# A change to a kernel

A Trainium2 kernel in raw Bass. Each change is traced through the code before it is run; then its result is given, and at the end why.

## The inputs

From the reference program:

~~~python
kernel_name = 'mk_early_fusion_d2_tok_img256_r4_4976a1'
~~~

The reference program's inputs, by name, type and shape:

~~~text
x: float32 [4, 64, 128, 64]
txt: float32 [4, 77, 64]
L0_tok_W: float32 [64, 1152]
L0_attn_pre_g: float32 [64]
L0_attn_pre_b: float32 [64]
L0_attn_post_g: float32 [64]
L0_attn_post_b: float32 [64]
L0_attn_norm_w: float32 [2, 64]
L0_attn_inproj_w: float32 [2, 512, 64]
L0_attn_conv_w: float32 [2, 256, 1, 4]
L0_attn_conv_b: float32 [2, 256]
L0_attn_xproj_w: float32 [2, 48, 256]
L0_attn_dtproj_w: float32 [2, 256, 16]
L0_attn_dtproj_b: float32 [2, 256]
L0_attn_A_log: float32 [2, 256, 16]
L0_attn_D_param: float32 [2, 256]
L0_attn_outproj_w: float32 [2, 64, 256]
L0_attn_normf_w: float32 [64]
L0_ffn_gamma: float32 [64]
L0_ffn_beta: float32 [64]
L0_ffn_Wr: float32 [64, 8]
L0_ffn_br: float32 [8]
L0_ffn_W1: float32 [8, 64, 128]
L0_ffn_b1: float32 [8, 128]
L0_ffn_W2: float32 [8, 128, 64]
L0_ffn_b2: float32 [8, 64]
L1_attn_A: float32 [64]
L1_attn_Bv: float32 [64]
L1_attn_C: float32 [64, 48]
L1_attn_M: float32 [48, 8, 1]
L1_attn_M_phi_plus: float32 [24, 64, 64]
L1_attn_M_phi_minus: float32 [24, 64, 64]
L1_ffn_router_w1: float32 [64, 32]
L1_ffn_router_b1: float32 [32]
L1_ffn_router_w2: float32 [32, 6]
L1_ffn_router_b2: float32 [6]
L1_ffn_expert_w1: float32 [6, 64, 64]
L1_ffn_expert_b1: float32 [6, 64]
L1_ffn_expert_w2: float32 [6, 64, 64]
L1_ffn_expert_b2: float32 [6, 64]
L1_ffn_expert_w3: float32 [6, 64, 64]
L1_ffn_expert_b3: float32 [6, 64]
~~~

## The kernel

This version passes the check below. Parts that the changes do not touch are left out, as marked.

~~~python
import concourse.bass as bass
import concourse.mybir as mybir
import numpy as np
from contextlib import ExitStack
BATCH, CH, TIME, VARS = 4, 64, 128, 64
TXT = 77
PATCH, STRIDE = 16, 8
NPATCH = (TIME + STRIDE - PATCH) // STRIDE + 1
FREQ = PATCH // 2 + 1
F = 64
TOK = VARS * NPATCH + TXT
CHK = 3
TC = TOK // CHK
PAIRCOLS = 2 * TOK
TILES = -(-PAIRCOLS // 128)
PADCOLS = TILES * 128
EPS = 1e-5
D, NS, R, KC = 256, 16, 16, 4
LAYERS = 2
SLOTS = BATCH * CHK
SW = TC + 4
E0, HID0 = 8, 128
SS, KF, KX = 64, 24, 8
CL = 8
NCH = -(-TOK // CL)
AW = CL - 1 + NCH * CL + 1
E1N, RH = 6, 32
XW = (TIME + STRIDE) // 2 * VARS
UW = 2 * TC
BIG = 1e30
SERIES_BELOW = 1.0 / 64
PD = 12
SKIP_AT = 7
POOL_GATE_AT = 5
PE_PIECE_AT, ACT_PIECE_AT, DVE_PIECE_AT = (1, 3, 5), (2, 4, 6, 8, 11), (7, 14, 18, 24, 26, 28)
V_PREG, V_PREB, V_POSTG, V_POSTB, V_NFW, V_G0, V_B0, V_RB1, V_A, V_BV = range(10)
M_CB, M_DTB, M_D, M_NW, M_A = 0, 2, 4, 6, 7
MCOLS = M_A + 2 * NS
W_U, W_G, W_X, W_DT, W_O, W_C = 0, 512, 768, 1024, 1280, 1664
W_SIZE = W_C + MCOLS + 1
V_EPS, V_EPS2 = 10, 11
V_SIZE = 12
C_SIZE = 416 + V_SIZE
E0_SIZE, E1_SIZE, ATT_SIZE = 2728, 3365, 400
def fusion_program(nc, t):
    fp32, bf16 = mybir.dt.float32, mybir.dt.bfloat16
    ALU, ACT, AX = mybir.AluOpType, mybir.ActivationFunctionType, mybir.AxisListType
    ds = bass.ds
    ctx = ExitStack()
    with ctx:
        def sb(name, shape, dt=fp32):
            return ctx.enter_context(nc.sbuf_tensor(name, shape, dt))
        def sem(name):
            return ctx.enter_context(nc.semaphore(name))
        H = sb("H", [128, PAIRCOLS])
        Z = sb("Z", [128, PADCOLS])
        big1 = sb("big1", [128, (2 * SLOTS + 1) * UW])
        X = big1[:, 0:BATCH * XW].rearrange("p (b m) -> p b m", b=BATCH)
        U = big1[:, 0:(SLOTS + 1) * UW]
        SG = big1[:, (SLOTS + 1) * UW:]
        QB = big1[:, 0:2 * F * SS].rearrange("p (s q e) -> p s q e", s=SS, q=2)
        ZS = big1[:, 2 * F * SS:(2 * F + NCH) * SS].rearrange("p (c s) -> p c s", s=SS)
        big2 = sb("big2", [128, NCH * 128])
        HB = big2[:, 0:2 * NS * TC].rearrange("p (j t) -> p j t", j=2 * NS)
        cut = [2 * NS * TC]
        def scan_buffer(n):
            cut[0] += n
            return big2[:, cut[0] - n:cut[0]]
# ... lines 69 to 72 left out
        bcs = [scan_buffer(184).bitcast(bf16)[:, 0:TC] for _ in range(2)]
        dt_ = [scan_buffer(UW) for _ in range(2)]
        dtu = [scan_buffer(UW), sb("dtu1", [128, UW])[:, :]]
        SH = big2[:, :].rearrange("p (b s c) -> p b s c", b=2, s=SS)
        ZT = big2[:, :].rearrange("p (b g m) -> p b g m", b=2, m=128)
        hn2 = sb("hn2", [128, max(SLOTS * SW, BATCH * AW)])
        LG = hn2[:, 0:AW * BATCH].rearrange("p (q b w) -> p q b w", q=2, b=2)
# ... lines 80 to 85 left out
        xdt = nb[:, 3 * TC:3 * TC + UW]
        spl = nb[:, 6 * TC:6 * TC + UW]
        res = nb[:, 5 * TC:6 * TC]
        prod[3], dbu[3] = nb[:, 2 * TC:3 * TC], nb[:, 8 * TC:9 * TC]
        cst = sb("cst", [128, C_SIZE])
        ident, center, mean = (cst[:, 128 * i:128 * i + 128] for i in range(3))
        selc, vec = cst[:, 384:416], cst[:, 416:416 + V_SIZE]
# ... lines 93 to 95 left out
        sel = sb("sel", [128, 32], bf16)
        mw = [sb(f"mw{l}", [128, W_SIZE]) for l in range(LAYERS)]
        psum = ctx.enter_context(nc.psum_tensor("psum", [128, 4096], fp32))
        e0 = big1[:, 0:E0_SIZE]
        w1z = big1[:, 0:2048].rearrange("p (e q h) -> p e q h", e=E0, q=2)
# ... lines 101 to 109 left out
        wtb = big2[:, 11008:11008 + PADCOLS // 2].bitcast(bf16)
# ... lines 111 to 131 left out
        def wu(l):
            return mw[l][:, W_U:W_U + 512].rearrange("p (k d) -> p k d", k=2)
        def wx(l):
            return mw[l][:, W_X:W_X + 256].rearrange("p (k m) -> p k m", k=2)
        def wo(l, half, par):
            at = W_O + 192 * half + 64 * (1 - par)
            return mw[l][:, at:at + 128]
        def bank(i, n=TC):
            return psum[:, 512 * i:512 * i + n]
        def col(l, i):
            return mw[l][:, W_C + i:W_C + i + 1]
# ... lines 143 to 153 left out
        a_exp, scaled, zsq, shifted, mats_ready, tap_step, sp_exp, sp_ln = (
            sem(n) for n in ("a_exp", "scaled", "zsq", "shifted", "mats_ready", "tap_step",
                             "sp_exp", "sp_ln"))
        spare = sem("spare")
        e0_loaded, e1_loaded, att_loaded = sem("e0_loaded"), sem("e1_loaded"), sem("att_loaded")
        logits, wtok_ready, wt_mm, wt_copied, wt_cast = (sem(n) for n in (
            "logits", "wtok_ready", "wt_mm", "wt_copied", "wt_cast"))
        wt_split, r_step, r_exp, wtok_zero = (sem(n) for n in (
            "wt_split", "r_step", "r_exp", "wtok_zero"))
        h1_ready, gelu_done, wrep, hs_done, e_out, h_e0 = (sem(n) for n in (
            "h1_ready", "gelu_done", "wrep", "hs_done", "e_out", "h_e0"))
# ... lines 165 to 176 left out
        T_SMALL = 1500
# ... lines 178 to 180 left out
        proj_ready, silu_done = sem("proj_ready"), sem("silu_done")
        outp_ready, z_updated = sem("outp_ready"), sem("z_updated")
        pre_mm, pre_act, bc_cast, pre_dve = sem("pre_mm"), sem("pre_act"), sem("bc_cast"), sem("pre_dve")
# ... lines 184 to 187 left out
        CR_SCAN, CR_DBU, CR_HC, CR_YACC, CR_CC, CR_YOUT = 4, 4, 4, 4, 2, 3
        SETUP = 16 * 6
# ... lines 190 to 209 left out
        def scan_pool(pool, l):
            with pool.Fori(0, 2) as bp:
                for si in range(6):
                    s = 6 * bp + si
                    S = 12 * l + s
# ... lines 215 to 230 left out
        def _(pool):
            nc.gpsimd.memset(hn2[:, :], 0.0).then_inc(zeroed, 1)
            nc.gpsimd.memset(Z[:, PAIRCOLS:], 0.0).then_inc(zeroed, 1)
            for l in range(LAYERS):
                scan_pool(pool, l)
            pool.wait_ge(z_updated, 15)
            nc.gpsimd.memset(wtok, 0.0).then_inc(wtok_zero, 1)
            nc.gpsimd.memset(hn2[:, 0:BATCH * AW], 0.0).then_inc(lg_zero, 1)
            pool.wait_ge(h_e0, 8)
            nc.gpsimd.memset(big1[:, 0:2 * F * SS], 0.0).then_inc(qb_zero, 1)
            pool.wait_ge(h_att, 22)
            nc.gpsimd.memset(wtok, 0.0).then_inc(wtok_zero, 1)
# ... lines 243 to 256 left out
        def rms_pe(pe, l):
            use = 1 + l
            with pe.Fori(0, 2) as bp:
# ... lines 260 to 264 left out
                for c in range(3):
                    pe.wait_ge(tap_step, 32 * l + 16 * bp + (4, 10, 16)[c])
                    for par in range(2):
                        slot = 6 * bp + 3 * par + c
                        for w in range(4):
                            i = 8 * c + 4 * par + w
                            pe.wait_ge(silu_done, 48 * l + 24 * bp + i + 1)
                            half, steps = w % 2, (2 if w < 2 else 1)
                            for k in range(steps):
                                wt = (wu(l)[:, k, 128 * half:128 * half + 128] if w < 2 else
                                      mw[l][:, W_G + 128 * half:W_G + 128 * half + 128])
                                last = nc.tensor.matmul(bank(6 + w % 2), wt,
                                                        hn2[:, ds(slot * SW + 3 - 2 * k, TC)],
                                                        start=(k == 0), stop=(k == steps - 1))
                            last.then_inc(proj_ready, 1)
        def pre_pe(pe, l, slot, piece):
            p = 13 * l + slot
            if piece == 0:
                pe.wait_ge(pre_act, 3 * p + 1)
                for k in range(2):
                    last = nc.tensor.matmul(bank(7), wx(l)[:, k, :],
                                            U[:, ds(slot * UW + k * TC, TC)],
                                            start=(k == 0), stop=(k == 1))
            else:
                pe.wait_ge(pre_act, 3 * p + piece + 1)
                if piece == 1:
                    pe.wait_ge(bc_cast, p + 1)
                last = nc.tensor.matmul(
                    bank(7), mw[l][:, W_DT + 128 * (piece - 1):W_DT + 128 * piece], ssmf,
                    start=True, stop=True)
            last.then_inc(pre_mm, 1)
        def rep_b(pe, l, s, n, q):
            S = 12 * l + s
            pe.wait_ge(dbu_done, 32 * S + 2 * n - 2 + CR_DBU)
            if n == 0 or n == NS:
                pe.wait_ge(pre_dve, PD * (13 * l + s + (n // NS)) + 4)
            q = (q + n // NS) % 2
            nc.tensor.matmul(bank(2 + n % 2), sel[:, n % NS:n % NS + 1].broadcast_to([128, 128]),
                             bcs[q], start=True, stop=True).then_inc(brep, 1)
        def rep_c(pe, l, s, n, q):
            pe.wait_ge(ccopied, 193 * l + 16 * s + n + CR_CC)
            q = (q + n // NS) % 2
            m = NS + n % NS
            nc.tensor.matmul(bank(4), sel[:, m:m + 1].broadcast_to([128, 128]),
                             bcs[q], start=True, stop=True).then_inc(crep, 1)
        def scan_pe(pe, l):
            pe.wait_ge(silu_done, 48 * (l + 1) + 2)
            for piece in range(3):
                pre_pe(pe, l, 0, piece)
            rep_b(pe, l, 0, 0, 0)
            rep_c(pe, l, 0, 0, 0)
            rep_b(pe, l, 0, 1, 0)
            with pe.Fori(0, 2) as bp:
                for si in range(6):
                    s, q = 6 * bp + si, si % 2
                    S = 12 * l + s
                    for n in range(NS):
                        rep_c(pe, l, s, n + 1, q)
                        rep_b(pe, l, s, n + 2, q)
                        if n in PE_PIECE_AT:
                            pre_pe(pe, l, s + 1, PE_PIECE_AT.index(n))
                        for half in range(2):
                            j = 2 * n + half
                            pe.wait_ge(hc_done, 32 * S + j + 1 + CR_HC)
                            if n == 0:
                                pe.wait_ge(y_out, 2 * S + half - 1 + CR_YOUT)
                            nc.tensor.matmul(bank(half), ident, prod[j % 4], start=(n == 0),
                                             stop=(n == NS - 1)).then_inc(y_acc, 1)
                            if n == SKIP_AT:
                                nc.tensor.matmul(bank(half), diag[:, half, :],
                                                 U[:, ds(s * UW + half * TC, TC)], start=False,
                                                 stop=False)
        def out_pe(pe, l):
            pe.wait_ge(gated, 13 * (l + 1) + 1)
            pe.wait_ge(da_ready, 388 * (l + 1))
            with pe.Fori(0, 2) as bp:
                for c in range(3):
                    pe.wait_ge(z_updated, 6 * l + 3 * bp + c - 2 + 3)
                    for i in range(4):
                        par, half = i // 2, i % 2
# ... lines 345 to 349 left out
        def spread_pe(pe, use):
            pe.wait_ge(wtok_ready, use + 1)
            for g in range(TILES):
                last = nc.tensor.matmul(psum[:, 512 + 128 * g:640 + 128 * g], wtok[:, g, :], ident,
                                        start=True, stop=True, skip_group_check=True)
            last.then_inc(wt_mm, 1)
        def experts0_pe(pe):
            pe.wait_ge(wt_split, 4)
            with pe.Fori(0, 3) as kk:
                for r in range(2):
# ... lines 360 to 362 left out
                    nc.tensor.matmul(bank(4 + r), b2bd, wtf[:, cols], start=True, stop=False,
                                     skip_group_check=True)
                    def down(u):
                        pe.wait_ge(hs_done, 16 * k + u + 1 + 4)
                        par = u % 2
                        nc.tensor.matmul(psum[64 * par:64 * par + 64,
                                              512 * (4 + r):512 * (4 + r) + TC],
                                         w2s[:, u // 2, :], hsc[u % 4], start=False, stop=u >= 14,
                                         skip_group_check=True).then_inc(e_out, 1)
                    for u in range(16):
                        e, par = u // 2, u % 2
                        pe.wait_ge(gelu_done, 16 * k + u - 1 + 2)
                        nc.tensor.matmul(bank(u % 2), w1z[:, e, par, :], Z[:, cols], start=True,
                                         stop=True).then_inc(h1_ready, 1)
                        pe.wait_ge(hs_done, 16 * k + u - 1 + 4)
                        i = 8 * par + e
                        nc.tensor.matmul(bank(2 + u % 2), sel[:, i:i + 1].broadcast_to([128, 128]),
                                         wtb[:, cols], start=True, stop=True).then_inc(wrep, 1)
                        if u >= 2:
                            down(u - 2)
                    down(14)
                    down(15)
        def experts1_pe(pe):
            pe.wait_ge(wt_split, 8)
            pe.wait_ge(sel2_ready, 1)
            with pe.Fori(0, 3) as kk:
                for r in range(2):
                    k = 2 * kk + r
                    cols = ds(k * TC, TC)
                    pe.wait_ge(h_e1, k + 1)
                    nc.tensor.matmul(bank(6 + r), b3bd, wtf[:, cols], start=True, stop=False)
                    def second(e):
                        pe.wait_ge(a1_done, 6 * k + e + 1 + 2)
                        pe.wait_ge(a2_done, 6 * k + e - 1 + 2)
                        nc.tensor.matmul(bank(2 + e % 2), w123[:, 1, e, :], hid[e % 2], start=True,
                                         stop=True).then_inc(l2_ready, 1)
                        pe.wait_ge(hs1_done, 6 * k + e - 1 + 2)
                        nc.tensor.matmul(bank(4 + e % 2), sel2[:, e, :], wtb[:, cols], start=True,
                                         stop=True).then_inc(wrep1, 1)
                    def third(e):
                        pe.wait_ge(hs1_done, 6 * k + e + 1 + 2)
                        nc.tensor.matmul(bank(6 + r), w123[:, 2, e, :], hsc[2 + e % 2], start=False,
                                         stop=e == E1N - 1).then_inc(e1_out, 1)
                    for e in range(E1N + 2):
                        if e < E1N:
                            pe.wait_ge(a1_done, 6 * k + e - 1 + 2)
                            nc.tensor.matmul(bank(e % 2), w123[:, 0, e, :], Z[:, cols], start=True,
                                             stop=True).then_inc(l1_ready, 1)
                        if 1 <= e <= E1N:
                            second(e - 1)
                        if e >= 2:
                            third(e - 2)
# ... lines 415 to 425 left out
            def q_group(g):
                if g >= 4:
                    pe.wait_ge(q_even, g - 3)
                    pe.wait_ge(q_odd, g - 3)
                for e in range(8):
                    for q in range(2):
                        at = 512 * (2 + g % 4) + SS * e
                        last = nc.tensor.matmul(psum[64 * q:64 * q + 64, at:at + SS],
                                                mv[:, 8 * g + e, :], ct, start=True, stop=True,
                                                skip_group_check=True)
                last.then_inc(q_mm, 1)
# ... lines 437 to 498 left out
            def token_outputs(bp):
                pe.wait_ge(zt_copied, 18 * (bp + 1))
                for g in range(NCH // 2):
                    at = 512 * (2 + 3 * bp) + 16 * g
                    last = nc.tensor.matmul(psum[:, at:at + 16], ZT[:, bp, g, :], apair,
                                            start=True, stop=True, skip_group_check=True)
                last.then_inc(f_out, 1)
# ... lines 506 to 591 left out
        def root_act(act, g, c, scale, bias):
            act.wait_ge(var_ready, g + c + 1)
            nc.scalar.activation(lnv[c], bank(3 + c), ACT.Ln, bias=col_eps(bias),
                                 scale=scale).then_inc(ln_done, 1)
            act.wait_ge(ln_done, g + c + 1)
            nc.scalar.activation(rstd[c], lnv[c], ACT.Exp, scale=-0.5).then_inc(rstd_ready, 1)
        def col_eps(v):
            return vec[:, V_EPS:V_EPS + 1] if v == EPS else vec[:, V_EPS2:V_EPS2 + 1]
        def norm_act(act, cn, rn, scale, bias):
            with act.Fori(0, 2) as bp:
                for c in range(3):
                    act.wait_ge(centered, 6 * cn + 3 * bp + c + 1)
                    nc.scalar.activation(sq[c], bank(c), ACT.Square).then_inc(squared, 1)
                for c in range(3):
                    root_act(act, 6 * rn + 3 * bp, c, scale, bias)
        def rms_act(act, l):
            use = 1 + l
            with act.Fori(0, 2) as bp:
# ... lines 610 to 612 left out
                for c in range(3):
                    for par in range(2):
                        slot = 6 * bp + 3 * par + c
                        for w in range(4):
                            i = 8 * c + 4 * par + w
                            half = w % 2
                            act.wait_ge(proj_ready, 48 * l + 24 * bp + i + 1)
                            dst = (U if w < 2 else SG)[:, ds(slot * UW + half * TC, TC)]
                            if w < 2:
                                nc.scalar.activation(dst, bank(6 + w % 2), ACT.Silu,
                                                     bias=col(l, M_CB + half)).then_inc(silu_done, 1)
                            else:
                                nc.scalar.activation(dst, bank(6 + w % 2),
                                                     ACT.Silu).then_inc(silu_done, 1)
                nc.scalar.preload_act_table_set("natural_log_exp_and_others")
        def pre_act_piece(act, l, slot, q, piece):
            p = 13 * l + slot
            if piece == 0:
                act.wait_ge(pre_mm, 3 * p + 1)
                nc.scalar.activation(ssmf, bank(7), ACT.Identity).then_inc(pre_act, 1)
                nc.scalar.activation(bcs[q], bank(7), ACT.Identity).then_inc(bc_cast, 1)
            elif piece < 3:
                act.wait_ge(pre_mm, 3 * p + piece + 1)
                half = piece - 1
                nc.scalar.activation(xdt[:, half * TC:(half + 1) * TC], bank(7), ACT.Identity,
                                     bias=col(l, M_DTB + half)).then_inc(pre_act, 1)
            elif piece == 3:
                act.wait_ge(pre_dve, PD * p + 5)
                nc.scalar.activation(spl, spl, ACT.Exp).then_inc(sp_exp, 1)
            else:
                act.wait_ge(pre_dve, PD * p + 9)
                nc.scalar.activation(spl, spl, ACT.Ln, bias=1.0).then_inc(sp_ln, 1)
        def decay(act, l, s, j, q):
            S = 12 * l + s
            n, half = j // 2, j % 2
            act.wait_ge(scanned, 32 * S + 2 * l + j - 1 + CR_SCAN)
            nc.scalar.activation(bank(5 + j % 2), dt_[q][:, half * TC:(half + 1) * TC], ACT.Exp,
                                 scale=col(l, M_A + half * NS + n)).then_inc(da_ready, 1)
        def copy_c(act, l, s, n):
            act.wait_ge(crep, 193 * l + 16 * s + n + 1)
            act.wait_ge(hc_done, 32 * (12 * l + s) + 2 * n - 2 + CR_HC)
            nc.scalar.activation(csb[n % 2], bank(4), ACT.Identity).then_inc(ccopied, 1)
        def scan_act(act, l):
            for piece in range(5):
                pre_act_piece(act, l, 0, 0, piece)
            act.wait_ge(pre_dve, PD * 13 * l + 11)
            for j in range(4):
                decay(act, l, 0, j, 0)
                if j == 1:
                    copy_c(act, l, 0, 0)
            with act.Fori(0, 2) as bp:
                for si in range(6):
                    s, q = 6 * bp + si, si % 2
                    S = 12 * l + s
                    for n in range(1, NS):
                        if n > 1:
                            decay(act, l, s, 2 * n, q)
                        copy_c(act, l, s, n)
                        if n > 1:
                            decay(act, l, s, 2 * n + 1, q)
                        if n in ACT_PIECE_AT:
                            pre_act_piece(act, l, s + 1, 1 - q, ACT_PIECE_AT.index(n))
                    act.wait_ge(pre_dve, PD * (13 * l + s + 1) + 11)
                    for j in range(2):
                        decay(act, l, s + 1, j, 1 - q)
                    copy_c(act, l, s + 1, 0)
                    for half in range(2):
                        act.wait_ge(y_acc, 32 * S + 31 + half + CR_YACC)
                        act.wait_ge(gated, 13 * l + s + 2)
                        nc.scalar.activation(y1[:, half * TC:(half + 1) * TC], bank(half),
                                             ACT.Identity).then_inc(y_out, 1)
                        decay(act, l, s + 1, 2 + half, 1 - q)
        def top2_act(act, use):
            act.wait_ge(r_step, t["r_top"][use])
            d = rt[:, T_SMALL + 36 * 4:T_SMALL + 36 * 5]
            nc.scalar.activation(d, d, ACT.Exp).then_inc(r_exp, 1)
        def spread_act(act, use):
            act.wait_ge(wt_mm, use + 1)
            nc.scalar.activation(wtf, psum[:, 512:512 + PADCOLS], ACT.Identity).then_inc(
                wt_copied, 1)
            nc.scalar.activation(wtb, psum[:, 512:512 + PADCOLS], ACT.Identity).then_inc(wt_cast, 1)
        def filter_act(act):
            act.wait_ge(qb_zero, 1)
            def q_even_group(g):
                act.wait_ge(q_mm, g + 1)
                nc.scalar.activation(QB[0:64, :, 0, 8 * g:8 * g + 8], psum[
                    0:64, 512 * (2 + g % 4):512 * (3 + g % 4)].rearrange("p (e s) -> p s e", e=8),
                    ACT.Identity).then_inc(q_even, 1)
            for g in range(8):
                q_even_group(g)
# ... lines 703 to 824 left out
        def rms_dve(dve, l, then):
# ... lines 826 to 835 left out
            with dve.Fori(0, 2) as bp:
# ... lines 837 to 841 left out
                for c in range(3):
                    dve.wait_ge(rstd_ready, g + c + 1)
                    for par in range(2):
# ... lines 845 to 847 left out
                        if c > 0:
                            dve.wait_ge(tap_step, at)
                            nc.vector.tensor_copy(
                                hn2[:, ds(slot * SW + 1, 3)],
                                hn2[:, ds((slot - 1) * SW + TC + 1, 3)]).then_inc(tap_step, 1)
                            dve.wait_ge(tap_step, at + 1)
                        for tap in range(2):
                            nc.vector.tensor_tensor(
# ... lines 856 to 858 left out
        def pre_dve_piece(dve, l, slot, q, piece):
            p = 13 * l + slot
            b = bcs[q]
            lo, hi = slice(64, 128), slice(96, 128)
            if piece == 0:
                dve.wait_ge(bc_cast, p + 1)
                dve.wait_ge(pre_act, 3 * p + 2)
                nc.vector.tensor_tensor(res[lo], ssmf[lo], b[lo], ALU.subtract).then_inc(pre_dve, 1)
                dve.wait_ge(pre_dve, PD * p + 1)
                nc.vector.tensor_copy(b[lo], res[lo]).then_inc(pre_dve, 1)
                dve.wait_ge(pre_dve, PD * p + 2)
                nc.vector.tensor_tensor(res[hi], res[hi], b[hi], ALU.subtract).then_inc(pre_dve, 1)
                dve.wait_ge(pre_dve, PD * p + 3)
                nc.vector.tensor_copy(b[hi], res[hi]).then_inc(pre_dve, 1)
            elif piece == 1:
                dve.wait_ge(pre_act, 3 * p + 4)
                nc.vector.tensor_scalar(spl, xdt, 40.0, None, ALU.min).then_inc(pre_dve, 1)
            elif piece == 2:
                dve.wait_ge(sp_exp, p + 1)
                tmp = dtu[q]
                nc.vector.tensor_scalar(tmp, spl, 1.0 / 3.0, -0.5, ALU.mult,
                                        ALU.add).then_inc(pre_dve, 1)
                dve.wait_ge(pre_dve, PD * p + 6)
                nc.vector.tensor_tensor(tmp, tmp, spl, ALU.mult).then_inc(pre_dve, 1)
                dve.wait_ge(pre_dve, PD * p + 7)
                nc.vector.scalar_tensor_tensor(dt_[q], tmp, 1.0, spl, ALU.add,
                                               ALU.mult).then_inc(pre_dve, 1)
                dve.wait_ge(pre_dve, PD * p + 8)
                nc.vector.tensor_scalar(tmp, spl, SERIES_BELOW, None, ALU.is_ge).then_inc(pre_dve, 1)
            elif piece == 3:
                dve.wait_ge(sp_ln, p + 1)
                nc.vector.tensor_tensor(spl, spl, xdt, ALU.max).then_inc(pre_dve, 1)
            elif piece == 4:
                nc.vector.copy_predicated(dt_[q], dtu[q].bitcast(mybir.dt.int32),
                                          spl).then_inc(pre_dve, 1)
            else:
                dve.wait_ge(pre_dve, PD * p + 11)
                nc.vector.tensor_tensor(dtu[q], dt_[q], U[:, ds(slot * UW, UW)],
                                        ALU.mult).then_inc(pre_dve, 1)
        def drive(dve, l, s, j, q):
            S = 12 * l + s
            n, half = j // 2, j % 2
            dve.wait_ge(brep, 194 * l + 16 * s + n + 1)
            dve.wait_ge(scanned, 32 * S + 2 * l + j - 3 + CR_SCAN)
            if j == 0:
                dve.wait_ge(pre_dve, PD * (13 * l + s) + 12)
            nc.vector.tensor_tensor(dbu[j % 4],
                                    dtu[q][:, half * TC:(half + 1) * TC], bank(2 + n % 2),
                                    ALU.mult).then_inc(dbu_done, 1)
        def scan_dve(dve, l):
            dve.wait_ge(silu_done, 48 * (l + 1) + 2)
            for piece in range(6):
                if piece == 4:
                    dve.wait_ge(pre_dve, PD * 13 * l + 10)
                    nc.vector.memset(ringc[:, 31:32], 0.0).then_inc(spare, 1)
                pre_dve_piece(dve, l, 0, 0, piece)
            with dve.Fori(0, 2) as bp:
                for si in range(6):
                    s, q, first = 6 * bp + si, si % 2, si % 3 == 0
                    S = 12 * l + s
                    drive(dve, l, s, 0, q)
                    for j in range(2 * NS):
                        if j == DVE_PIECE_AT[4]:
                            dve.wait_ge(pre_dve, PD * (13 * l + s + 1) + 10)
                        if j + 1 < 2 * NS:
                            drive(dve, l, s, j + 1, q)
                        dve.wait_ge(da_ready, 388 * l + 32 * s + j + 1)
                        dve.wait_ge(dbu_done, 32 * S + j + 1 + CR_DBU)
                        nc.vector.tensor_tensor_scan(
                            HB[:, j, :], bank(5 + j % 2), dbu[j % 4],
                            0.0 if first else HB[:, j, TC - 1:TC], ALU.mult,
                            ALU.add).then_inc(scanned, 1)
                        if j in DVE_PIECE_AT:
                            pre_dve_piece(dve, l, s + 1, 1 - q, DVE_PIECE_AT.index(j))
            dve.wait_ge(da_ready, 388 * l + 386)
            nc.vector.memset(ringc[:, 30:31], 0.0).then_inc(scanned, 2)
        def out_dve(dve, l):
            with dve.Fori(0, 2) as bp:
                for c in range(3):
                    dve.wait_ge(outp_ready, 6 * l + 3 * bp + c + 1)
                    z = Z[:, ds(bp * TOK + c * TC, TC)]
                    nc.vector.tensor_tensor(z, z, bank(c), ALU.add).then_inc(z_updated, 1)
        r_count = [0]
        def route_dve(dve, use, n, br, idx):
            G = 2 * TILES
            def then(ins):
                r_count[0] += 1
                ins.then_inc(r_step, 1)
                dve.wait_ge(r_step, r_count[0])
            def wide(i):
                return rt[:, 288 * i:288 * i + G * n].rearrange("p (g e) -> p g e", e=n)
            def small(i):
                return rt[:, T_SMALL + 36 * i:T_SMALL + 36 * i + 36]
            def spread(v):
                return v.unsqueeze(2).broadcast_to([128, G, n])
# ... lines 954 to 965 left out
            def first(src, m, oh):
                then(nc.vector.tensor_reduce(small(m), src, AX.X, ALU.max))
                then(nc.vector.tensor_tensor(eq, src, spread(small(m)), ALU.is_equal))
                then(nc.vector.tensor_tensor(eq, eq, row(idx), ALU.mult))
                then(nc.vector.tensor_reduce(small(3), eq, AX.X, ALU.max))
                then(nc.vector.tensor_tensor(oh, eq, spread(small(3)), ALU.is_equal))
# ... lines 972 to 1000 left out
            def then(ins):
                n[0] += 1
                ins.then_inc(a_step, 1)
                dve.wait_ge(a_step, n[0])
# ... lines 1005 to 1020 left out
        def filter_dve(dve):
# ... lines 1022 to 1057 left out
            for i in range(CL):
                n = NCH if i < TOK - CL * (NCH - 1) else NCH - 1
                dve.wait_ge(taps_mm, i + 1)
                for bp in range(2):
                    at = bp * TOK + i
                    h = H[:, at:at + CL * (n - 1) + 1:CL]
                    nc.vector.tensor_tensor(h, h, psum[:, 512 * (4 + i % 2) + NCH * bp:
                                                       512 * (4 + i % 2) + NCH * bp + n],
                                            ALU.add).then_inc(h_att, 1)
            for bp in range(2):
                for g in range(18):
# ... lines 1069 to 1074 left out
                for c in range(3):
                    n = min(512, TOK - 512 * c)
                    h = H[:, bp * TOK + 512 * c:bp * TOK + 512 * c + n]
                    nc.vector.tensor_tensor(h, h, bank(2 + 3 * bp + c, n),
                                            ALU.add).then_inc(h_att, 1)
        @block.vector
        def _(dve):
            steps = [0]
            def then(ins):
                steps[0] += 1
                ins.then_inc(dve_step, 1)
                dve.wait_ge(dve_step, steps[0])
            for i, (ring, count) in enumerate(((scanned, CR_SCAN), (dbu_done, CR_DBU),
                                               (hc_done, CR_HC), (y_acc, CR_YACC),
                                               (ccopied, CR_CC), (y_out, CR_YOUT), (normed, 3),
                                               (silu_done, 2), (z_updated, 3), (pre_act, 1),
                                               (gated, 1), (gelu_done, 2), (hs_done, 4),
                                               (e_out, 4), (h_e0, 2), (a1_done, 2), (a2_done, 2),
                                               (l2_ready, 2), (hs1_done, 2), (e1_out, 2),
# ... lines 1094 to 1147 left out
            with dve.Fori(0, 3) as kk:
                for r in range(2):
# ... lines 1150 to 1157 left out
                    h = H[:, ds(k * TC, TC)]
                    nc.vector.tensor_tensor(h, h, bank(6 + r), ALU.add).then_inc(h_e1, 1)
def _layout(i):
    a = {k: np.asarray(v) for k, v in i.items()}
# ... lines 1162 to 1174 left out
    cst = np.zeros((128, C_SIZE), f4)
# ... lines 1176 to 1182 left out
                 (V_B0, "L0_ffn_beta")):
        cst[:, 416 + v] = dup(a[n])
    cst[:, 416 + V_EPS], cst[:, 416 + V_EPS2] = EPS, EPS * EPS
    d["cst"] = cst
    d["txt"] = a["txt"].reshape(2, 2, TXT, F).transpose(1, 3, 0, 2).reshape(128, 2 * TXT)
    inp = np.zeros((128, 2048), f4)
    for l in range(LAYERS):
# ... lines 1190 to 1215 left out
        rows = slice(64 * q, 64 * q + 64)
# ... lines 1217 to 1229 left out
        rows = slice(64 * q, 64 * q + 64)
# ... lines 1231 to 1256 left out
def kernel(**inputs):
# ... lines 1258 to 1262 left out
    t = {k: nc.dram_tensor("in_" + k, v.shape, _mybir.dt.float32, kind="ExternalInput").ap()
         for k, v in arrays.items()}
    t["out"] = nc.dram_tensor("out_h", (128, PAIRCOLS), _mybir.dt.float32,
# ... lines 1266 to 1271 left out
~~~

## The check

Each version is built for the chip and then run in the instruction-level simulator with its race detector on. The run must end, and the outputs must be finite and agree with the reference within bounds. A version can fail by a data race, a semaphore race, a deadlock, NaN or inf, wrong values, a read of memory that it has not written, or a refusal by the build. The simulator fills memory that was never written with NaN and refuses most reads of bytes that still belong to an earlier tile. The race detector takes semaphore waits and drains, with what follows from them, as order. Queue order serves between TensorE's matmuls and transposes, except in the row-tile case below; on another engine it does not order a compute instruction's write after an earlier compute instruction's read, whatever the distance. It also counts as data races, when nothing orders them, two engines on one PSUM bank and 32-partition quadrant, reads included; two matmuls from different row tiles of one tiling mode into one bank and quadrant; and two Pool instructions in which different Q7 cores both read or both write the same 16 partitions, the cores being counted from each operand's start partition. A wait on an engine's compute instruction covers its earlier compute instructions. Most reads of SBUF or PSUM bytes last written under another tensor's name are refused, padding included.

## Change 1, to the kernel above

~~~diff
--- before.py
+++ after.py
@@ -28,18 +28,21 @@
 XW = (TIME + STRIDE) // 2 * VARS
 UW = 2 * TC
 BIG = 1e30
+LEAD = 3.0 ** (-1 / 3)
 SERIES_BELOW = 1.0 / 64
-PD = 12
+PD = 7
 SKIP_AT = 7
 POOL_GATE_AT = 5
-PE_PIECE_AT, ACT_PIECE_AT, DVE_PIECE_AT = (1, 3, 5), (2, 4, 6, 8, 11), (7, 14, 18, 24, 26, 28)
+PE_PIECE_AT = (0, 3, 5)
+ACT_PIECE_AT = (2, 3, 5, 7, 4, 8, 6, 8, 9, 10, 11, 12, 13, 14)
+DVE_PIECE_AT = (7, 13, 22, 23, 29, 30, 30)
 V_PREG, V_PREB, V_POSTG, V_POSTB, V_NFW, V_G0, V_B0, V_RB1, V_A, V_BV = range(10)
 M_CB, M_DTB, M_D, M_NW, M_A = 0, 2, 4, 6, 7
 MCOLS = M_A + 2 * NS
 W_U, W_G, W_X, W_DT, W_O, W_C = 0, 512, 768, 1024, 1280, 1664
 W_SIZE = W_C + MCOLS + 1
-V_EPS, V_EPS2 = 10, 11
-V_SIZE = 12
+V_EPS, V_EPS2, V_LNA, V_CUT = 10, 11, 12, 13
+V_SIZE = 14
 C_SIZE = 416 + V_SIZE
 E0_SIZE, E1_SIZE, ATT_SIZE = 2728, 3365, 400
 def fusion_program(nc, t):
@@ -154,6 +157,7 @@
         a_exp, scaled, zsq, shifted, mats_ready, tap_step, sp_exp, sp_ln = (
             sem(n) for n in ("a_exp", "scaled", "zsq", "shifted", "mats_ready", "tap_step",
                              "sp_exp", "sp_ln"))
+        sp_abs = sem("sp_abs")
         spare = sem("spare")
         e0_loaded, e1_loaded, att_loaded = sem("e0_loaded"), sem("e1_loaded"), sem("att_loaded")
         logits, wtok_ready, wt_mm, wt_copied, wt_cast = (sem(n) for n in (
@@ -269,11 +273,12 @@
                         for w in range(4):
                             i = 8 * c + 4 * par + w
                             pe.wait_ge(silu_done, 48 * l + 24 * bp + i + 1)
+                            at = bank((0, 1, 6, 7)[w])
                             half, steps = w % 2, (2 if w < 2 else 1)
                             for k in range(steps):
                                 wt = (wu(l)[:, k, 128 * half:128 * half + 128] if w < 2 else
                                       mw[l][:, W_G + 128 * half:W_G + 128 * half + 128])
-                                last = nc.tensor.matmul(bank(6 + w % 2), wt,
+                                last = nc.tensor.matmul(at, wt,
                                                         hn2[:, ds(slot * SW + 3 - 2 * k, TC)],
                                                         start=(k == 0), stop=(k == steps - 1))
                             last.then_inc(proj_ready, 1)
@@ -288,7 +293,7 @@
             else:
                 pe.wait_ge(pre_act, 3 * p + piece + 1)
                 if piece == 1:
-                    pe.wait_ge(bc_cast, p + 1)
+                    pe.wait_ge(bc_cast, 3 * p + 1)
                 last = nc.tensor.matmul(
                     bank(7), mw[l][:, W_DT + 128 * (piece - 1):W_DT + 128 * piece], ssmf,
                     start=True, stop=True)
@@ -297,7 +302,7 @@
             S = 12 * l + s
             pe.wait_ge(dbu_done, 32 * S + 2 * n - 2 + CR_DBU)
             if n == 0 or n == NS:
-                pe.wait_ge(pre_dve, PD * (13 * l + s + (n // NS)) + 4)
+                pe.wait_ge(bc_cast, 3 * (13 * l + s + (n // NS)) + 3)
             q = (q + n // NS) % 2
             nc.tensor.matmul(bank(2 + n % 2), sel[:, n % NS:n % NS + 1].broadcast_to([128, 128]),
                              bcs[q], start=True, stop=True).then_inc(brep, 1)
@@ -308,7 +313,7 @@
             nc.tensor.matmul(bank(4), sel[:, m:m + 1].broadcast_to([128, 128]),
                              bcs[q], start=True, stop=True).then_inc(crep, 1)
         def scan_pe(pe, l):
-            pe.wait_ge(silu_done, 48 * (l + 1) + 2)
+            pe.wait_ge(silu_done, 48 * (l + 1) + 4)
             for piece in range(3):
                 pre_pe(pe, l, 0, piece)
             rep_b(pe, l, 0, 0, 0)
@@ -369,17 +374,20 @@
                                               512 * (4 + r):512 * (4 + r) + TC],
                                          w2s[:, u // 2, :], hsc[u % 4], start=False, stop=u >= 14,
                                          skip_group_check=True).then_inc(e_out, 1)
-                    for u in range(16):
-                        e, par = u // 2, u % 2
-                        pe.wait_ge(gelu_done, 16 * k + u - 1 + 2)
-                        nc.tensor.matmul(bank(u % 2), w1z[:, e, par, :], Z[:, cols], start=True,
-                                         stop=True).then_inc(h1_ready, 1)
-                        pe.wait_ge(hs_done, 16 * k + u - 1 + 4)
-                        i = 8 * par + e
-                        nc.tensor.matmul(bank(2 + u % 2), sel[:, i:i + 1].broadcast_to([128, 128]),
-                                         wtb[:, cols], start=True, stop=True).then_inc(wrep, 1)
-                        if u >= 2:
-                            down(u - 2)
+                    for e in range(E0):
+                        for par in range(2):
+                            u = 2 * e + par
+                            pe.wait_ge(gelu_done, 16 * k + u - 1 + 2)
+                            nc.tensor.matmul(bank(u % 2), w1z[:, e, par, :], Z[:, cols], start=True,
+                                             stop=True).then_inc(h1_ready, 1)
+                            pe.wait_ge(hs_done, 16 * k + u - 1 + 4)
+                            i = 8 * par + e
+                            nc.tensor.matmul(bank(2 + u % 2),
+                                             sel[:, i:i + 1].broadcast_to([128, 128]),
+                                             wtb[:, cols], start=True, stop=True).then_inc(wrep, 1)
+                        if e >= 1:
+                            down(2 * e - 2)
+                            down(2 * e - 1)
                     down(14)
                     down(15)
         def experts1_pe(pe):
@@ -619,29 +627,44 @@
                             act.wait_ge(proj_ready, 48 * l + 24 * bp + i + 1)
                             dst = (U if w < 2 else SG)[:, ds(slot * UW + half * TC, TC)]
                             if w < 2:
-                                nc.scalar.activation(dst, bank(6 + w % 2), ACT.Silu,
+                                nc.scalar.activation(dst, bank((0, 1, 6, 7)[w]), ACT.Silu,
                                                      bias=col(l, M_CB + half)).then_inc(silu_done, 1)
                             else:
-                                nc.scalar.activation(dst, bank(6 + w % 2),
+                                nc.scalar.activation(dst, bank((0, 1, 6, 7)[w]),
                                                      ACT.Silu).then_inc(silu_done, 1)
                 nc.scalar.preload_act_table_set("natural_log_exp_and_others")
         def pre_act_piece(act, l, slot, q, piece):
             p = 13 * l + slot
+            half = piece % 2
+            cols = slice(half * TC, (half + 1) * TC)
             if piece == 0:
                 act.wait_ge(pre_mm, 3 * p + 1)
                 nc.scalar.activation(ssmf, bank(7), ACT.Identity).then_inc(pre_act, 1)
+            elif piece == 1:
                 nc.scalar.activation(bcs[q], bank(7), ACT.Identity).then_inc(bc_cast, 1)
-            elif piece < 3:
-                act.wait_ge(pre_mm, 3 * p + piece + 1)
-                half = piece - 1
-                nc.scalar.activation(xdt[:, half * TC:(half + 1) * TC], bank(7), ACT.Identity,
+            elif piece < 4:
+                act.wait_ge(pre_mm, 3 * p + piece)
+                nc.scalar.activation(xdt[:, cols], bank(7), ACT.Identity,
                                      bias=col(l, M_DTB + half)).then_inc(pre_act, 1)
-            elif piece == 3:
-                act.wait_ge(pre_dve, PD * p + 5)
-                nc.scalar.activation(spl, spl, ACT.Exp).then_inc(sp_exp, 1)
+            elif piece < 6:
+                rows = (slice(64, 128), slice(96, 128))[half]
+                act.wait_ge(pre_dve, PD * p + half + 1)
+                nc.scalar.activation(bcs[q][rows], res[rows], ACT.Identity).then_inc(bc_cast, 1)
+            elif piece < 8:
+                act.wait_ge(pre_act, 3 * p + half + 3)
+                nc.scalar.activation(spl[:, cols], xdt[:, cols], ACT.Abs).then_inc(sp_abs, 1)
+            elif piece < 10:
+                act.wait_ge(sp_abs, 2 * p + half + 1)
+                nc.scalar.activation(spl[:, cols], spl[:, cols], ACT.Exp, scale=-1.0,
+                                     bias=vec[:, V_LNA:V_LNA + 1]).then_inc(sp_exp, 1)
+            elif piece < 12:
+                act.wait_ge(sp_exp, 2 * p + half + 1)
+                nc.scalar.activation(dtu[q][:, cols], spl[:, cols], ACT.Relu,
+                                     bias=vec[:, V_CUT:V_CUT + 1])
             else:
-                act.wait_ge(pre_dve, PD * p + 9)
-                nc.scalar.activation(spl, spl, ACT.Ln, bias=1.0).then_inc(sp_ln, 1)
+                act.wait_ge(pre_dve, PD * p + 4)
+                nc.scalar.activation(spl[:, cols], spl[:, cols], ACT.Ln, bias=1.0,
+                                     scale=1.0 / LEAD).then_inc(sp_ln, 1)
         def decay(act, l, s, j, q):
             S = 12 * l + s
             n, half = j // 2, j % 2
@@ -653,9 +676,9 @@
             act.wait_ge(hc_done, 32 * (12 * l + s) + 2 * n - 2 + CR_HC)
             nc.scalar.activation(csb[n % 2], bank(4), ACT.Identity).then_inc(ccopied, 1)
         def scan_act(act, l):
-            for piece in range(5):
+            for piece in (0, 1, 2, 3, 4, 5, 6, 7, 8, 9, 10, 11, 12, 13):
                 pre_act_piece(act, l, 0, 0, piece)
-            act.wait_ge(pre_dve, PD * 13 * l + 11)
+            act.wait_ge(pre_dve, PD * 13 * l + 6)
             for j in range(4):
                 decay(act, l, 0, j, 0)
                 if j == 1:
@@ -670,9 +693,10 @@
                         copy_c(act, l, s, n)
                         if n > 1:
                             decay(act, l, s, 2 * n + 1, q)
-                        if n in ACT_PIECE_AT:
-                            pre_act_piece(act, l, s + 1, 1 - q, ACT_PIECE_AT.index(n))
-                    act.wait_ge(pre_dve, PD * (13 * l + s + 1) + 11)
+                        for piece, at in enumerate(ACT_PIECE_AT):
+                            if at == n:
+                                pre_act_piece(act, l, s + 1, 1 - q, piece)
+                    act.wait_ge(pre_dve, PD * (13 * l + s + 1) + 6)
                     for j in range(2):
                         decay(act, l, s + 1, j, 1 - q)
                     copy_c(act, l, s + 1, 0)
@@ -861,38 +885,29 @@
             b = bcs[q]
             lo, hi = slice(64, 128), slice(96, 128)
             if piece == 0:
-                dve.wait_ge(bc_cast, p + 1)
+                dve.wait_ge(bc_cast, 3 * p + 1)
                 dve.wait_ge(pre_act, 3 * p + 2)
                 nc.vector.tensor_tensor(res[lo], ssmf[lo], b[lo], ALU.subtract).then_inc(pre_dve, 1)
-                dve.wait_ge(pre_dve, PD * p + 1)
-                nc.vector.tensor_copy(b[lo], res[lo]).then_inc(pre_dve, 1)
-                dve.wait_ge(pre_dve, PD * p + 2)
+            elif piece == 1:
+                dve.wait_ge(bc_cast, 3 * p + 2)
                 nc.vector.tensor_tensor(res[hi], res[hi], b[hi], ALU.subtract).then_inc(pre_dve, 1)
+            elif piece == 2:
+                dve.wait_ge(sp_exp, 2 * p + 2)
+                nc.vector.scalar_tensor_tensor(dt_[q], spl, -0.5 / LEAD ** 2, spl, ALU.add,
+                                               ALU.mult).then_inc(pre_dve, 1)
+            elif piece == 3:
                 dve.wait_ge(pre_dve, PD * p + 3)
-                nc.vector.tensor_copy(b[hi], res[hi]).then_inc(pre_dve, 1)
-            elif piece == 1:
-                dve.wait_ge(pre_act, 3 * p + 4)
-                nc.vector.tensor_scalar(spl, xdt, 40.0, None, ALU.min).then_inc(pre_dve, 1)
-            elif piece == 2:
-                dve.wait_ge(sp_exp, p + 1)
-                tmp = dtu[q]
-                nc.vector.tensor_scalar(tmp, spl, 1.0 / 3.0, -0.5, ALU.mult,
-                                        ALU.add).then_inc(pre_dve, 1)
-                dve.wait_ge(pre_dve, PD * p + 6)
-                nc.vector.tensor_tensor(tmp, tmp, spl, ALU.mult).then_inc(pre_dve, 1)
-                dve.wait_ge(pre_dve, PD * p + 7)
-                nc.vector.scalar_tensor_tensor(dt_[q], tmp, 1.0, spl, ALU.add,
+                nc.vector.scalar_tensor_tensor(dt_[q], dt_[q], 1.0 / LEAD, spl, ALU.add,
                                                ALU.mult).then_inc(pre_dve, 1)
-                dve.wait_ge(pre_dve, PD * p + 8)
-                nc.vector.tensor_scalar(tmp, spl, SERIES_BELOW, None, ALU.is_ge).then_inc(pre_dve, 1)
-            elif piece == 3:
-                dve.wait_ge(sp_ln, p + 1)
-                nc.vector.tensor_tensor(spl, spl, xdt, ALU.max).then_inc(pre_dve, 1)
             elif piece == 4:
                 nc.vector.copy_predicated(dt_[q], dtu[q].bitcast(mybir.dt.int32),
                                           spl).then_inc(pre_dve, 1)
+            elif piece == 5:
+                dve.wait_ge(pre_dve, PD * p + 5)
+                nc.vector.scalar_tensor_tensor(dt_[q], xdt, 0.0, dt_[q], ALU.max,
+                                               ALU.add).then_inc(pre_dve, 1)
             else:
-                dve.wait_ge(pre_dve, PD * p + 11)
+                dve.wait_ge(pre_dve, PD * p + 6)
                 nc.vector.tensor_tensor(dtu[q], dt_[q], U[:, ds(slot * UW, UW)],
                                         ALU.mult).then_inc(pre_dve, 1)
         def drive(dve, l, s, j, q):
@@ -901,15 +916,15 @@
             dve.wait_ge(brep, 194 * l + 16 * s + n + 1)
             dve.wait_ge(scanned, 32 * S + 2 * l + j - 3 + CR_SCAN)
             if j == 0:
-                dve.wait_ge(pre_dve, PD * (13 * l + s) + 12)
+                dve.wait_ge(pre_dve, PD * (13 * l + s) + 7)
             nc.vector.tensor_tensor(dbu[j % 4],
                                     dtu[q][:, half * TC:(half + 1) * TC], bank(2 + n % 2),
                                     ALU.mult).then_inc(dbu_done, 1)
         def scan_dve(dve, l):
-            dve.wait_ge(silu_done, 48 * (l + 1) + 2)
-            for piece in range(6):
+            dve.wait_ge(silu_done, 48 * (l + 1) + 4)
+            for piece in range(7):
                 if piece == 4:
-                    dve.wait_ge(pre_dve, PD * 13 * l + 10)
+                    dve.wait_ge(sp_ln, 2 * (13 * l) + 2)
                     nc.vector.memset(ringc[:, 31:32], 0.0).then_inc(spare, 1)
                 pre_dve_piece(dve, l, 0, 0, piece)
             with dve.Fori(0, 2) as bp:
@@ -919,7 +934,7 @@
                     drive(dve, l, s, 0, q)
                     for j in range(2 * NS):
                         if j == DVE_PIECE_AT[4]:
-                            dve.wait_ge(pre_dve, PD * (13 * l + s + 1) + 10)
+                            dve.wait_ge(sp_ln, 2 * (13 * l + s + 2))
                         if j + 1 < 2 * NS:
                             drive(dve, l, s, j + 1, q)
                         dve.wait_ge(da_ready, 388 * l + 32 * s + j + 1)
@@ -1087,7 +1102,7 @@
             for i, (ring, count) in enumerate(((scanned, CR_SCAN), (dbu_done, CR_DBU),
                                                (hc_done, CR_HC), (y_acc, CR_YACC),
                                                (ccopied, CR_CC), (y_out, CR_YOUT), (normed, 3),
-                                               (silu_done, 2), (z_updated, 3), (pre_act, 1),
+                                               (silu_done, 4), (z_updated, 3), (pre_act, 1),
                                                (gated, 1), (gelu_done, 2), (hs_done, 4),
                                                (e_out, 4), (h_e0, 2), (a1_done, 2), (a2_done, 2),
                                                (l2_ready, 2), (hs1_done, 2), (e1_out, 2),
@@ -1183,6 +1198,7 @@
                  (V_B0, "L0_ffn_beta")):
         cst[:, 416 + v] = dup(a[n])
     cst[:, 416 + V_EPS], cst[:, 416 + V_EPS2] = EPS, EPS * EPS
+    cst[:, 416 + V_LNA], cst[:, 416 + V_CUT] = np.log(LEAD), -LEAD * SERIES_BELOW
     d["cst"] = cst
     d["txt"] = a["txt"].reshape(2, 2, TXT, F).transpose(1, 3, 0, 2).reshape(128, 2 * TXT)
     inp = np.zeros((128, 2048), f4)
~~~

### Trace

1. Hunks in order.
- Constants: `LEAD` new, `PD` 12 to 7, three new piece tables, `V_LNA`, `V_CUT`, `V_SIZE` 14 (the `cst` tile grows by 8 bytes per partition).
- Semaphore `sp_abs` added.
- `rms_pe` and `rms_act`: projection outputs move from banks 6, 7 to banks 0, 1, 6, 7; `silu_done` seed 2 to 4.
- `pre_pe`, `rep_b`, `scan_pe`: waits on `bc_cast` (three per slot) and `silu_done`.
- `experts0_pe`: loop regrouped in pairs.
- `pre_act_piece`: 14 pieces on `ssmf`, `bcs`, `xdt`, `res`, `spl`, `dtu`.
- `scan_act`: order of pieces and `pre_dve` waits.
- `pre_dve_piece`, `drive`, `scan_dve`: seven pieces, new `pre_dve` and `sp_ln` targets.
- `_layout`: two new columns.

2. Do the four projection banks reuse safely? Matmul i waits `silu_done, 48 * l + 24 * bp + i + 1`. With seed 4, i=4 needs 5, so silu 0 has read bank 0. For i=23, 24 less the seed gives 20 silus, so number 19, the previous user of bank 7, is done. Banks 0 and 1 were read before by DVE in `out_dve`; `pe.wait_ge(tap_step, ...)` names later DVE work and so covers it. The scan's wait on `48 * (l + 1) + 4` covers all the silus before `bank(half)` is used as the y accumulator. Part of `rms_pe` and `rms_act` is left out; the printed accesses close.

3. Is the arithmetic right? Abs, then Exp with scale -1 and bias ln LEAD, gives L·e with e = exp(-|x|). DVE piece 2 gives L²e² - e/(2L). Piece 3 adds 1/L and multiplies by L·e: L³e³ - e²/2 + e, and L³ = 1/3, the series of ln(1+e). Relu(L·e - L/64) is positive only for e above 1/64, so its bits make a valid mask. Ln with scale 1/L gives ln(1+e), and piece 5 adds max(x, 0). This is softplus, so no wrong value comes from here. `vec` columns 12 and 13 are filled by `cst[:, 416 + V_LNA], cst[:, 416 + V_CUT] = ...`.

4. Bank 7 and `bcs`: PE piece 1 waits `pre_act` 3p+2 and `bc_cast` 3p+1, so both readers of piece 0's output are done. PE piece 2 waits 3p+3 and piece 0 of the next slot waits 3p+4, the end of ACT piece 3. `rep_b` waits `bc_cast` 3p+3, after ACT pieces 1, 4 and 5. The residuals alternate by DVE piece 0, ACT 4, DVE 1, ACT 5, each with its wait. These close.

5. `experts0_pe`: at e=1, u=2 and 3 wait `hs_done` 5 and 6, that is hs 0 and 1 (seed 4). Neither needs `down(0)`, as the seed of `e_out` is 4 as well. At e=7 `down(12)` and `down(13)` run, then 14 and 15 follow. Each u has one matmul per semaphore as before. The printed lines show no cycle; part of the function is left out.

6. ACT prologue of `scan_act`, l=0, p=0. The pieces run 0 to 13 in a row.
- Pieces 8, 9: Exp into `spl` halves, `sp_exp` 1 and 2.
- Piece 10: `act.wait_ge(sp_exp, 2 * p + half + 1)`, reads `spl[:, 0:TC]`, writes `dtu[q]`, no increment.
- Piece 11: waits `sp_exp` 2, reads the other half, no increment.
- Piece 12: `act.wait_ge(pre_dve, PD * p + 4)`, writes `spl[:, 0:TC]` with Ln in place.
Does anything order piece 12's write after piece 10's read? `pre_dve` 4 comes from DVE piece 3, which waits `pre_dve` 3 from piece 2, which waits `sp_exp` 2 from ACT piece 9. Piece 9 precedes piece 10, so the chain covers nothing at or after piece 10. Piece 10 carries no semaphore and piece 11's wait also names piece 9. Under the check, ACT queue order does not order a write after an earlier read. The pair 10/12 is therefore unordered, and so is 11/13. The Trainium skill's page on PSUM calls the ScalarE queue a strict FIFO, but the check's detector takes only waits and drains as order. This is a data race at layer 0, slot 0.

7. Does the same pair close inside the loop? Piece 10 runs at n=11, piece 12 at n=13. Between them `decay` 26 waits for scan 24, which waited on `da_ready` of decay 24, issued after piece 10. For pieces 11 and 13, decay 28 at n=14 waits for scan 26, which waited on decay 26, issued after piece 11. So the loop copies are ordered; only the prologue is exposed.

8. Is the `dtu` mask itself ordered? Its DVE reader, piece 4, comes after `dve.wait_ge(sp_ln, 2 * (13 * l) + 2)`, which names ACT piece 13 and covers pieces 10 and 11. In the loop, old readers of `dtu[1 - q]` are the drives of slot s-1; ACT piece 4 waits on DVE piece 0, issued later than they were. This closes.

9. DVE pieces in the loop: `DVE_PIECE_AT = (7, 13, 22, 23, 29, 30, 30)` with the unchanged lines `if j in DVE_PIECE_AT:` and `DVE_PIECE_AT.index(j)`. At j=30, `index(30)` is 5 and it is evaluated once. Does piece 6 run at all? j=31 is not in the table, so no. ACT's loop was rewritten with `enumerate`, DVE's was not. Slot 0's prologue gives `pre_dve` 7; the first loop trip adds six, total 13. At s=1, `drive` with j=0 waits `PD * (13 * l + s) + 7` = 14. DVE itself is the only producer shown, so it stops there for ever.

10. Other loop waits: ACT at the end of trip 0 waits 7+6 = 13, which is met. `dve.wait_ge(sp_ln, 2 * (13 * l + s + 2))` at j=29 needs 4 at s=0; ACT piece 13 at n=14 supplies it after decay 29, and DVE needs nothing beyond that. ACT piece 12 needs DVE piece 3 at j=23, long past. No earlier stop than step 9.

11. Ranking: both faults stand on every schedule. The unordered Relu read and Ln write of `spl` lie in the prologue of the first scan, before the first loop trip; the missing piece 6 stops the kernel only at slot 1. With the detector on, the forecast is that the data race is met first, with the hang behind it as the likely alternative report.

Verdict before the run: it fails with a data race (chance of passing: 2 in 100).

### Result

The version deadlocked.

~~~text
DeadlockException: Deadlock detected!
simulate(): machine quiescent with 10 timeline(s) still parked — deadlock:
  Core 0: DVE waits for an instruction of its own.
  The program has branches, so an instruction said to be still to come may never run.
  Core 0: DVE is stuck at I-14633 (TensorTensor, kernel.py:920): pre_dve (Sem188) is 13 and must be >= 14. DVE I-14384 (TensorTensor, kernel.py:890) adds 1 on each pass of its loop, and DVE is stuck in that loop at I-14633; 78 more instructions would add to it.
  Core 0: SP is stuck at I-63 (DMACopy, kernel.py:206): z_updated (Sem184) is 3 and must be >= 15. DVE I-16304 (TensorTensor, kernel.py:955) would add 1, but comes 790 instructions after I-14633, where DVE is stuck; 5 more instructions would add to it.
  Core 0: PL is stuck at I-331 (TensorTensor, kernel.py:225): scanned (Sem194) is 36 and must be >= 37. DVE I-14305 (TensorScalarPtr, kernel.py:942) adds 1 on each pass of its loop, and DVE is stuck in that loop at I-14633; 385 more instructions would add to it.
  Core 0: ACT is stuck at I-9759 (Activation, kernel.py:672): scanned (Sem194) is 36 and must be >= 37. DVE I-14305 (Tenso
~~~

## Trying a fix

Step 9 holds: DVE at line 920 is `drive` for s=1, j=0, with `pre_dve` 13 (7 + 6) against 14, as `DVE_PIECE_AT.index(j)` yields only piece 5 at j=30. Enumeration supplies piece 6. Step 6's prologue read-write pair on `spl` needs a semaphore too.

~~~diff
--- before.py
+++ after.py
@@ -159,4 +159,5 @@
                              "sp_exp", "sp_ln"))
         sp_abs = sem("sp_abs")
+        sp_cut = sem("sp_cut")
         spare = sem("spare")
         e0_loaded, e1_loaded, att_loaded = sem("e0_loaded"), sem("e1_loaded"), sem("att_loaded")
@@ -661,7 +662,8 @@
                 act.wait_ge(sp_exp, 2 * p + half + 1)
                 nc.scalar.activation(dtu[q][:, cols], spl[:, cols], ACT.Relu,
-                                     bias=vec[:, V_CUT:V_CUT + 1])
+                                     bias=vec[:, V_CUT:V_CUT + 1]).then_inc(sp_cut, 1)
             else:
                 act.wait_ge(pre_dve, PD * p + 4)
+                act.wait_ge(sp_cut, 2 * p + 2)
                 nc.scalar.activation(spl[:, cols], spl[:, cols], ACT.Ln, bias=1.0,
                                      scale=1.0 / LEAD).then_inc(sp_ln, 1)
@@ -944,6 +946,7 @@
                             0.0 if first else HB[:, j, TC - 1:TC], ALU.mult,
                             ALU.add).then_inc(scanned, 1)
-                        if j in DVE_PIECE_AT:
-                            pre_dve_piece(dve, l, s + 1, 1 - q, DVE_PIECE_AT.index(j))
+                        for piece, at in enumerate(DVE_PIECE_AT):
+                            if at == j:
+                                pre_dve_piece(dve, l, s + 1, 1 - q, piece)
             dve.wait_ge(da_ready, 388 * l + 386)
             nc.vector.memset(ringc[:, 30:31], 0.0).then_inc(scanned, 2)
~~~

Each slot now adds seven to `pre_dve`, so `drive` at s=1 finds 14. Pieces 5 and 6 both run at j=30, each behind its own wait. `sp_cut` rises by two per slot, and both Ln pieces wait for both Relu reads, which always come earlier in ACT's order. One more semaphore is used. The remaining risk lies in left-out readers of banks 0 and 1 or of `silu_done`, and in later slots that the deadlock hid. Chance of passing: 82 in 100.

The patched version passed the check.

The run confirms that the loop now issues all seven pieces and that the hang is gone; the patched version was not run on a chip. Enumeration cures the fault. "needs a semaphore too" is not shown: no run tested `sp_cut` alone, and no run reported the pair. The order that it gives to each Relu read and the Ln write of the same half is redundant in the loop by step 7, and it costs one semaphore. Neither the tables nor any overlap they set up is undone.

## Why change 1 failed

The rule comes from the code: a wait for a count needs as many increments as it names. Before the change, `DVE_PIECE_AT` held six distinct entries, so `if j in DVE_PIECE_AT:` with `.index(j)` issued each piece once and all twelve increments of `PD` came per slot. A chip would hang as well; the Trainium skill's page on debugging hangs lists unsatisfiable semaphore waits as a cause.

The trace in hindsight. Step 9 found the deadlock and its exact numbers. Step 11 went wrong by putting step 6 first, "the data race is met first", and by saying that "both faults stand on every schedule".

Step 6 took the prologue's Relu read of `spl` and the later Ln write as a race that the check would report. The failing run had passed the prologue, since 32 scans of the first slot were done, and it reported a deadlock and no race. The patched version orders the pair with `sp_cut`, so its pass does not show whether the check would refuse the pair. No printed wait orders it without `sp_cut`: `pre_dve` 4 reaches back only to piece 9, as step 6 said. Why no race was reported is not settled. For a chip, step 6 itself cited the strict FIFO of ScalarE's queue; the pass adds nothing there.

The missing piece was provable from the table and `.index(j)` alone. It should have outranked a suspicion that rested on how the detector treats one engine's own read and write.

To carry over. When a schedule table gains a repeated entry, check that every loop dispatching from it handles repeats: `in` with `.index` runs only the first match, so count the increments of one slot against the next slot's wait.
